# A change to a kernel

A Trainium2 kernel in raw Bass. Each change is traced through the code before it is run; then its result is given, and at the end why.

## The inputs

From the reference program:

~~~python
kernel_name = 'mk_adaln_d2_jaxref_r8_c1f089'
~~~

The reference program's inputs, by name, type and shape:

~~~text
L0_attn_x: float32 [4, 1024, 128]
L0_attn_Wq: float32 [128, 128]
L0_attn_Wk: float32 [128, 128]
L0_attn_Wv: float32 [128, 128]
L0_attn_Wo: float32 [128, 128]
L0_attn_bo: float32 [128]
L0_attn_rel_emb: float32 [32, 16]
L0_ffn_Wg: float32 [8, 128]
L0_ffn_W1: float32 [8, 256, 128]
L0_ffn_b1: float32 [8, 256]
L0_ffn_A1: float32 [8, 16, 128]
L0_ffn_B1: float32 [8, 256, 16]
L0_ffn_W2: float32 [8, 128, 256]
L0_ffn_b2: float32 [8, 128]
L0_ffn_A2: float32 [8, 16, 256]
L0_ffn_B2: float32 [8, 128, 16]
L0_ffn_W3: float32 [8, 256, 128]
L0_ffn_b3: float32 [8, 256]
L0_ffn_A3: float32 [8, 16, 128]
L0_ffn_B3: float32 [8, 256, 16]
L0_c: float32 [4, 128]
L0_wmod: float32 [128, 768]
L1_attn_Wq: float32 [128, 1024]
L1_attn_Wk: float32 [128, 1024]
L1_attn_Wv: float32 [128, 1024]
L1_attn_Wr: float32 [1024, 128]
L1_ffn_wqkv: float32 [2, 128, 1536]
L1_ffn_q_scale: float32 [2, 64]
L1_ffn_k_scale: float32 [2, 64]
L1_ffn_wo: float32 [2, 512, 128]
L1_ffn_ln_g: float32 [2, 128]
L1_ffn_ln_b: float32 [2, 128]
L1_ffn_w1: float32 [2, 128, 682]
L1_ffn_b1: float32 [2, 682]
L1_ffn_w2: float32 [2, 341, 128]
L1_ffn_b2: float32 [2, 128]
L1_c: float32 [4, 128]
L1_wmod: float32 [128, 768]
~~~

## The kernel

This version passes the check below. Parts that the changes do not touch are left out, as marked.

~~~python
import math
from contextlib import ExitStack
import numpy as np
import concourse.bass as bass
from concourse import mybir
F32 = mybir.dt.float32
F32R = mybir.dt.float32r
BF16 = mybir.dt.bfloat16
U32 = mybir.dt.uint32
ALU = mybir.AluOpType
ACT = mybir.ActivationFunctionType
AX = mybir.AxisListType.X
ds = bass.ds
P = 128
BATCH, SEQ, DIM = 4, 1024, 128
TOKENS = BATCH * SEQ
TILES = TOKENS // P
TB = SEQ // P
BANK = 512
# ... lines 20 to 25 left out
LDEPTH, LHEADS, LDH, LWIN = 2, 8, 64, 64
INNER = LHEADS * LDH
# ... lines 28 to 42 left out
    half = np.arange(0, LDH, 2, dtype=np.float32)
# ... lines 44 to 59 left out
def allocate(nc, ctx, g):
    def sb(name, shape, dt=F32):
        return ctx.enter_context(nc.sbuf_tensor(name, shape, dt))
    g.x = sb("x", [P, TILES, DIM])
    g.hT = sb("hT", [P, TOKENS])
    g.ident = sb("ident", [P, P])
    g.mod_cols = sb("mod_cols", [P, 2, 6, BATCH])
    g.gate_rows = sb("gate_rows", [P, 2, 2, BATCH, DIM])
    g.ps = ctx.enter_context(nc.psum_tensor("ps", [P, 8, BANK], F32))
# ... lines 69 to 74 left out
def setup(nc, g):
    stage_sems = []
    with ExitStack() as ctx:
        ctx.callback(give_back, nc, stage_sems)
        def sb(name, shape, dt=F32):
            return ctx.enter_context(nc.sbuf_tensor(name, shape, dt))
        def sem(name):
            return kept(nc, stage_sems, name)
# ... lines 83 to 97 left out
        loaded, bias_loaded, rel_one, silu_done, wide, mod_mm, mod_out, bias_out, stored, step = map(sem, (
            "set_loaded", "set_bias_loaded", "set_rel_one", "set_silu", "set_wide", "set_mod_mm",
            "set_mod_out", "set_bias_out", "set_stored", "set_step"))
# ... lines 101 to 187 left out
        def sem(name):
            return kept(nc, stage_sems, tag + name)
# ... lines 190 to 196 left out
        held = sem("held")
# ... lines 198 to 247 left out
def split_project(nc, g):
    stage_sems = []
    with ExitStack() as ctx:
        ctx.callback(give_back, nc, stage_sems)
        def sb(name, shape, dt=F32):
            return ctx.enter_context(nc.sbuf_tensor(name, shape, dt))
        def sem(name):
            return kept(nc, stage_sems, name)
# ... lines 256 to 319 left out
        self.rows = 32 if layer == 0 else 64
# ... lines 321 to 346 left out
    def product(self, J, s):
        if s and s - 1 < self.steps(J - 1):
            return J - 1, s - 1
        if s == 0 and self.steps(J - 2) == 8:
            return J - 2, 7
        return None, None
# ... lines 353 to 372 left out
def settle(eng, sem):
    eng.sem_inc(sem, 1)
def turns(eng, plan, turn):
    last = plan.JOBS // 4 - 1
# ... lines 377 to 385 left out
def attention(nc, g, layer):
    plan = Plan(layer)
    tag = f"a{layer}_"
    rows = plan.rows
# ... lines 390 to 393 left out
    with ExitStack() as ctx:
        ctx.callback(give_back, nc, stage_sems)
        def sb(name, shape, dt=F32):
            return ctx.enter_context(nc.sbuf_tensor(tag + name, shape, dt))
        def sem(name):
            return kept(nc, stage_sems, tag + name)
# ... lines 400 to 413 left out
        probs = [sb(f"probs{n}", [P, 2, 4, SEQ]) for n in range(2)]
        turned = [[sb(f"turned{h}{n}", [P, BANK]) for n in range(2)] for h in range(2)]
        plain_min = sb("plain_min", [P, 16])
        row_min = sb("row_min", [P, 16])
        row_sum = sb("row_sum", [P, 2, 8])
        inv_sum = sb("inv_sum", [P, 8])
        inv_wide = sb("inv_wide", [P, 4, 2, 64])
        inv_rows = sb("inv_rows", [P, BANK])
        out_T = sb("out_T", [P, BANK])
# ... lines 423 to 426 left out
        scores_done = sem("scores_done")
        plain_done = sem("plain_done")
        min_done = sem("min_done")
        probs_done = sem("probs_done")
        turn_done = [sem(f"turn_done{h}") for h in range(2)]
        turned_out = [sem(f"turned_out{h}") for h in range(2)]
        product_done = sem("product_done")
        inv_done = sem("inv_done")
        wide_done = sem("wide_done")
        out_done = sem("out_done")
# ... lines 437 to 441 left out
            v_done = sem("v_done")
# ... lines 443 to 448 left out
            v_done = sem("v_done")
        cleared = sem("cleared")
        held = {e: sem("held_" + e) for e in ("dve", "pool", "sp")}
        def unit(u):
            return u // 2, u % 2
        with nc.Block() as block:
# ... lines 455 to 628 left out
            def _(dve):
                def split(it, jj, J, key):
                    _, p, n = key
                    a, h, half = n // 4, n // 2 % 2, n % 2
# ... lines 633 to 635 left out
                    count = lambda J2: 8 * (J2 // 2 + 1) + n + 1
# ... lines 637 to 640 left out
                    if a == 0:
                        done = dve.tensor_tensor(q_stack[p % 2][1][:, h, cols], shared, hi.bitcast(F32), ALU.subtract)
                    else:
                        low = hi[64:128].bitcast(F32)
                        done = dve.tensor_tensor(k_stack[p % 2][64:128, h, cols], shared[64:128], low, ALU.subtract)
# ... lines 646 to 651 left out
                def turn(it, jj, J):
                    for s in range(8):
                        i, h = unit(s)
                        if J < JOBS:
# ... lines 656 to 658 left out
                            sc = scores_bank(s)
# ... lines 660 to 667 left out
                            if layer == 0:
                                if s == 0:
                                    wait(dve, table_done, it, jj, lambda J2: J2 // 2 + 1)
                                add = toeplitz[n][:, h, 2 * P - rest:]
                            else:
                                if s == 0 and J == 0:
                                    dve.wait_ge(cleared, 2)
                                add = causal_rows[:, 0:rest]
                            settle(dve, held["dve"])
                            dve.tensor_tensor_reduce(out=sc[:, plain:width], in0=sc[:, plain:width], in1=add, scale=1.0,
                                                     scalar=floor, op0=ALU.add, op1=ALU.min,
                                                     accum_out=row_min[:, slot:slot + 1]).then_inc(min_done, 1)
# ... lines 680 to 724 left out
            def _(act):
# ... lines 726 to 735 left out
                def turn(it, jj, J):
                    for s in range(8):
                        i, h = unit(s)
                        if 0 <= J - 1 < JOBS and s < plan.steps(J - 1):
                            wait(act, turn_done[1], it, jj, lambda J2: plan.step(J2 - 1) + s + 1)
                            wait(act, product_done, it, jj, lambda J2: plan.step(J2 - 1) + s - 1)
                            off = plan.first(J - 1, s)
                            act.activation(turned[1][s % 2][:, off:], turn_bank[1][:, off:], ACT.Copy)\
                               .then_inc(turned_out[1], 1)
                        if J < JOBS:
                            wait(act, min_done, it, jj, lambda J2: 8 * J2 + s + 1)
                            if s == 0:
                                wait(act, turn_done[1], it, jj, lambda J2: plan.step(J2 - 1))
                                wait(act, inv_done, it, jj, lambda J2: J2 - 1)
                            slot = 8 * (J % 2) + s
                            width = plan.width(J, i)
                            act.activation(probs[J % 2][:, h, i, 0:width], scores_bank(s)[:, 0:width], ACT.Exp,
                                           bias=row_min[:, slot:slot + 1], scale=-1.0,
                                           accum_out=row_sum[:, J % 2, s:s + 1]).then_inc(probs_done, 1)
                        for key in plan.items(J, s):
                            if key[0] == "prep" and key[2] >= 8:
                                wait(act, item_done, it, jj, lambda J2: plan.index["prep", J2 // 2 + 1, key[2]] + 1)
                                copy_v(it, jj, J, key)
                            if key[0] == "r":
                                wait(act, item_done, it, jj, lambda J2: plan.index["r", J2 - 1, 0] + 1)
                                wait(act, out_done, it, jj, lambda J2: J2 - 1)
                                act.activation(inv_rows[:], shared, ACT.Copy).then_inc(item_out, 1)
# ... lines 763 to 766 left out
def experts(nc, g):
# ... lines 768 to 770 left out
    with ExitStack() as ctx:
        ctx.callback(give_back, nc, stage_sems)
        def sb(name, shape, dt=F32):
            return ctx.enter_context(nc.sbuf_tensor("e_" + name, shape, dt))
        def sem(name):
            return kept(nc, stage_sems, "e_" + name)
# ... lines 777 to 784 left out
        b2 = sb("b2", [EXPERTS, DIM])
# ... lines 786 to 803 left out
        loaded, low_done, merged = sem("loaded"), sem("low_done"), sem("merged")
        logit_mm, logit_out, turn_done, route, exp_done, gate_turned, gate_out = map(sem, (
            "logit_mm", "logit_out", "turn_done", "route", "exp_done", "gate_turned", "gate_out"))
        merges = [("13", a, e) for a in range(2) for e in range(0, EXPERTS, 2)] + [("2", 0, e) for e in range(0, EXPERTS, 2)]
        with nc.Block() as block:
# ... lines 809 to 815 left out
            def _(pe):
# ... lines 817 to 827 left out
                for n, (kind, a, e) in enumerate(merges):
                    if n >= 4:
                        pe.wait_ge(merged, n - 3)
                    for j in range(2):
# ... lines 832 to 834 left out
                        else:
                            for m in range(2):
                                col = (2 * j + m) * DIM
# ... lines 838 to 860 left out
            def _(dve):
# ... lines 862 to 879 left out
                wide = [P, TILES, EXPERTS]
# ... lines 881 to 898 left out
        with nc.Block() as block:
            @block.gpsimd
            def _(pool):
                with pool.Fori(0, CHUNKS) as c:
# ... lines 903 to 905 left out
            def _(pe):
                pe.sem_inc(bias_mm, 1)
                pe.sem_inc(down_done, 2)
# ... lines 909 to 916 left out
                with pe.Fori(0, CHUNKS) as c:
                    for e in range(EXPERTS):
                        for m in range(2):
                            i = 2 * e + m
                            pe.wait_ge(hidden_done, c * EM + i + 1)
                            for n, w in enumerate((w1, w3)):
# ... lines 923 to 925 left out
                        if e == 0:
                            pe.wait_ge(bias_in, c + 1)
                            pe.wait_ge(bias_out, c + 1)
                            for t in range(4):
                                mm = pe.matmul(g.ps[:, 6, t * DIM:(t + 1) * DIM], gates_chunk[:, t * P:(t + 1) * P], b2[:],
# ... lines 931 to 936 left out
            def _(act):
                act.sem_inc(bias_out, 1)
                with act.Fori(0, CHUNKS) as c:
                    for i in range(EM):
                        act.wait_ge(up_done, c * EM + i + 1)
                        act.activation(silu[i % 2][:], g.ps[:, i % 2, :], ACT.Silu, bias=b13[:, 0, i // 2, i % 2:i % 2 + 1])\
                           .then_inc(silu_done, 1)
                        if i == 1:
                            act.wait_ge(bias_mm, c + 2)
                            act.wait_ge(gated_done, c + 1)
                            act.activation(acc[:].rearrange("p t d -> p (t d)"), g.ps[:, 6, :], ACT.Copy).then_inc(bias_out, 1)
            @block.vector
            def _(dve):
                dve.sem_inc(hidden_done, 2)
                dve.sem_inc(acc_done, 2)
                dve.sem_inc(gated_done, 1)
                def accumulate(c, e):
# ... lines 954 to 958 left out
                    for t in range(4):
                        last = dve.scalar_tensor_tensor(
                            acc[:, t, :], g.ps[:, 4 + e % 2, t * DIM:(t + 1) * DIM],
                            gates[:, ds(c * 4 + t, 1), e:e + 1].rearrange("p a e -> p (a e)"), acc[:, t, :], ALU.mult, ALU.add)
                    last.then_inc(acc_done, 1)
                with dve.Fori(0, CHUNKS) as c:
                    for e in range(EXPERTS):
                        for m in range(2):
                            i = 2 * e + m
                            dve.wait_ge(silu_done, c * EM + i + 1)
                            dve.wait_ge(down_done, c * EXPERTS + e + 1)
                            dve.scalar_tensor_tensor(hidden[e % 2][m][:], g.ps[:, 2 + i % 2, :], b13[:, 1, e, m:m + 1],
                                                     silu[i % 2][:], ALU.add, ALU.mult).then_inc(hidden_done, 1)
                        if e:
                            accumulate(c, e - 1)
                    accumulate(c, EXPERTS - 1)
                    dve.wait_ge(acc_done, c * EXPERTS + EXPERTS + 2)
                    dve.tensor_tensor(gated[:], acc[:], g.gate_rows[:, 0, 1, ds(c // 2, 1), :].to_broadcast([P, 4, DIM]),
                                      ALU.mult).then_inc(gated_done, 1)
                    dve.wait_ge(gated_done, c + 2)
                    rowsx = g.x[:, ds(c * 4, 4), :]
                    dve.tensor_tensor(rowsx, rowsx, gated[:], ALU.add).then_inc(x_done, 1)
def shifted(z, rows, b, t0, n):
    lo = t0 + (1 if rows.start else 0)
    return z[rows, ds(b, 1), ds(lo, n)].rearrange("p a t -> p (a t)")
TOP, LOW = slice(0, 64), slice(64, 128)
def local_attention(nc, g, layer):
    stage_sems = []
    with ExitStack() as ctx:
        ctx.callback(give_back, nc, stage_sems)
        def sb(name, shape, dt=F32):
            return ctx.enter_context(nc.sbuf_tensor(f"t{layer}_{name}", shape, dt))
# ... lines 991 to 1001 stand in the diff
        norm = sb("norm", [P, 16])
        inv_norm = sb("inv_norm", [P, 16])
# ... lines 1004 to 1033 stand in the diff
                for dst, src in ((w[:], g.wqkv[layer]), (wo[:], g.wo[layer]), (rot[:], g.rotary), (mask[:], g.band)):
                    sp.dma_start(dst, src).then_inc(loaded, 16)
                for n, src in enumerate((g.q_scale, g.k_scale)):
# ... lines 1037 to 1208 stand in the diff
                        d, o = slice(32 * h, 32 * h + 32), slice(32 - 32 * h, 64 - 32 * h)
                        last = dve.tensor_tensor(rot[:, :, a, 1, d], rot[:, :, a, 1, d], sc[:, o].unsqueeze(1).to_broadcast([P, TB, 32]), ALU.mult)
                    last = dve.tensor_tensor(rot[:, :, a, 0, :], rot[:, :, a, 0, :], sc.unsqueeze(1).to_broadcast([P, TB, LDH]), ALU.mult)
                last.then_inc(tables, 1)
# ... lines 1213 to 1288 stand in the diff
        ctx.callback(give_back, nc, stage_sems)
        def sb(name, shape, dt=F32):
            return ctx.enter_context(nc.sbuf_tensor(f"m{layer}_{name}", shape, dt))
        def sem(name):
            return kept(nc, stage_sems, f"m{layer}_{name}")
        CHUNKS = TOKENS // BANK
        SIZES = (P, P, LHID - 2 * P)
        w1 = sb("w1", [P, 2 * LHID])
        w1_scaled = sb("w1_scaled", [P, 2 * LHID])
        w2 = sb("w2", [P, 3, DIM])
        b1 = sb("b1", [P, 2, 3])
        cols = sb("cols", [P, 3])
        mean_of = sb("mean_of", [P, P])
        centred = sb("centred", [P, BANK])
        squares = sb("squares", [P, BANK])
        variance = sb("variance", [P, BANK])
        std = sb("std", [P, BANK])
        rstd = sb("rstd", [P, BANK])
        normed = [sb(f"normed{n}", [P, BANK]) for n in range(2)]
        gelu = [sb(f"gelu{n}", [P, BANK]) for n in range(2)]
        hidden = [sb(f"hidden{n}", [P, BANK]) for n in range(3)]
        loaded, ready, shift_mm, folded = sem("loaded"), sem("ready"), sem("shift_mm"), sem("folded")
        mean_done, centred_done, square_done, var_done, eps_done, std_done, rstd_done, normed_done = map(sem, (
            "mean_done", "centred_done", "square_done", "var_done", "eps_done", "std_done", "rstd_done", "normed_done"))
        up_done, gelu_done, hidden_done, down_done, z_done, held = map(sem, (
            "up_done", "gelu_done", "hidden_done", "down_done", "z_done", "held"))
        def unit_cols(k, j):
            start = k * LHID + j * P
            return slice(start, start + SIZES[j])
        def z_shifted(z, c):
            return z[:, ds(c // 2, 1), ds((c % 2) * BANK, BANK)].rearrange("p a t -> p (a t)")
        with nc.Block() as block:
            @block.sync
            def _(sp):
                for dst, src in ((w1[:], g.mw1[layer]), (w2[:], g.mw2[layer]), (b1[:], g.mb1[layer]), (cols[:], g.mcols[layer])):
                    sp.dma_start(dst, src).then_inc(loaded, 16)
            @block.gpsimd
            def _(pool):
                pool.memset(mean_of[:], 1.0 / DIM).then_inc(ready, 1)
            @block.tensor
            def _(pe):
                def mean(n, c):
                    pe.wait_ge(centred_done, n + 1)
                    pe.matmul(g.ps[:, 0, :], mean_of[:], z_shifted(g.zB, c), start=True, stop=True).then_inc(mean_done, 1)
                def var(n):
                    pe.wait_ge(square_done, n + 1)
                    pe.wait_ge(eps_done, n + 1)
                    pe.matmul(g.ps[:, 1, :], mean_of[:], squares[:], start=True, stop=True).then_inc(var_done, 1)
# ... lines 1337 to 1344 left out
                def down(c, u, j):
                    pe.wait_ge(hidden_done, c * 3 + j + 3)
                    if j == 0:
                        pe.wait_ge(z_done, c + 1)
                    pe.matmul(g.ps[:, 6 + u, :], w2[0:SIZES[j], j, :], hidden[j][0:SIZES[j], :], start=(j == 0),
                              stop=(j == 2)).then_inc(down_done, 1)
                pe.sem_inc(down_done, 3)
                pe.wait_ge(loaded, 64)
                pe.wait_ge(ready, 1)
# ... lines 1354 to 1361 left out
                with pe.Fori(0, CHUNKS // 2) as cc:
# ... lines 1363 to 1373 left out
            def _(act):
                def square(n):
                    act.wait_ge(centred_done, n + 2)
                    if not isinstance(n, int):
                        act.wait_ge(var_done, n)
                    act.activation(squares[:], centred[:], ACT.Square).then_inc(square_done, 1)
# ... lines 1380 to 1382 left out
                def gate(c, u, j):
                    i = 3 * u + j
                    act.wait_ge(up_done, c * 3 + j + 1)
                    rows = slice(0, SIZES[j])
# ... lines 1387 to 1399 left out
            def _(dve):
# ... lines 1401 to 1416 left out
                def norm(n, u):
# ... lines 1418 to 1423 left out
                def multiply(c, u, j):
                    i = 3 * u + j
                    rows = slice(0, SIZES[j])
# ... lines 1427 to 1430 left out
                def add(c, u):
                    dve.wait_ge(down_done, c * 3 + 6)
                    for rows in (TOP, LOW):
                        t0 = (c % 2) * BANK
                        last = dve.scalar_tensor_tensor(shifted(g.zA, rows, c // 2, t0, BANK), g.ps[rows, 6 + u, :], cols[rows, 2:3],
                                                        shifted(g.zB, rows, c // 2, t0, BANK), ALU.add, ALU.add)
                    last.then_inc(z_done, 1)
# ... lines 1438 to 1458 left out
        def sem(name):
            return kept(nc, stage_sems, "f_" + name)
# ... lines 1461 to 1492 left out
def program(nc, g, stages=("l0a", "l0f", "l1a", "l1f")):
    with ExitStack() as ctx:
# ... lines 1495 to 1514 left out
        if "l1f" in stages:
            g.zA = ctx.enter_context(nc.sbuf_tensor("zA", [P, BATCH, SEQ + 1], F32))
            g.zB = ctx.enter_context(nc.sbuf_tensor("zB", [P, BATCH, SEQ + 1], F32))
# ... lines 1518 to 1525 left out
def store(nc, g):
    stored = nc.alloc_semaphore("stored")
# ... lines 1528 to 1597 left out
~~~

## The check

Each version is built for the chip and then run in the instruction-level simulator with its race detector on. The run must end, and the outputs must be finite and agree with the reference within bounds. A version can fail by a data race, a semaphore race, a deadlock, NaN or inf, wrong values, a read of memory that it has not written, or a refusal by the build. The simulator fills memory that was never written with NaN and refuses most reads of bytes that still belong to an earlier tile.

## Change 1, to the kernel above

~~~diff
--- before.py
+++ after.py
@@ -991,11 +991,12 @@
         def sem(name):
             return kept(nc, stage_sems, f"t{layer}_{name}")
         G = 4
+        KEYS = P + LWIN
         w = sb("w", [P, 3 * INNER])
         wo = sb("wo", [P, 4, DIM])
         scale_rows = sb("scale_rows", [P, 2, LDH])
         rot = sb("rot", [P, TB, 2, 2, LDH])
-        mask = sb("mask", [P, 2, 192])
+        mask = sb("mask", [P, 2, KEYS])
         half = sb("half", [P, 16])
         h_tile = [sb(f"h_tile{n}", [P, P]) for n in range(2)]
         squares = sb("squares", [P, 2 * INNER])
@@ -1004,30 +1005,52 @@
         by_cos = sb("by_cos", [P, 16, LDH])
         by_sin = sb("by_sin", [P, 16, LDH])
         rotated = sb("rotated", [P, 16, LDH])
-        q_T = [sb(f"q_T{n}", [P, 4, P]) for n in range(2)]
-        k_T = [sb(f"k_T{n}", [P, 4, P]) for n in range(4)]
-        v = [sb(f"v{n}", [P, INNER]) for n in range(4)]
+        q_T = [[sb(f"q_T{n}{odd}", [P, 4, P]) for odd in range(2)] for n in range(2)]
+        k_ring = sb("k_ring", [P, 4, (TB + 1) * P])
+        v_ring = sb("v_ring", [P, TB + 1, INNER])
         row_min = sb("row_min", [P, 2, G])
-        row_sum = sb("row_sum", [P, 2, 2 * G])
-        inv_sum = sb("inv_sum", [P, 2 * G])
+        row_sum = sb("row_sum", [P, 2, G])
+        inv_sum = sb("inv_sum", [P, 2, G])
         probs = [sb(f"probs{n}", [P, G, 2 * P]) for n in range(2)]
         probs_T = [sb(f"probs_T{n}", [P, 2, BANK]) for n in range(2)]
-        out = sb("out", [P, INNER])
         out_T = sb("out_T", [P, 4, P])
-        loaded, ready, tables = sem("loaded"), sem("ready"), sem("tables")
-        h_done, qkv_done, square_done, v_done, sum_done, rotate_done = map(sem, (
-            "h_done", "qkv_done", "square_done", "v_done", "sum_done", "rotate_done"))
-        root_done, inv_done, pool_step, rotated_done = map(sem, ("root_done", "inv_done", "pool_step", "rotated_done"))
-        scores_done, min_done, probs_done = map(sem, ("scores_done", "min_done", "probs_done"))
-        turn_done, out5, out6 = map(sem, ("turn_done", "out5", "out6"))
-        product_done, norm_out, proj_done, sum_inv, inv_sum_done, held = map(sem, (
-            "product_done", "norm_out", "proj_done", "sum_inv", "inv_sum_done", "held"))
-        qk_banks = g.ps[:, 0:2, :].rearrange("p a n -> p (a n)")
+        h_done = sem("h_done")
+        qkv_done = sem("qkv_done")
+        square_done, v_done = sem("square_done"), sem("v_done")
+        sum_done = sem("sum_done")
+        root_done = sem("root_done")
+        floor_done, inv_done = sem("floor_done"), sem("inv_done")
+        rotate_done = sem("rotate_done")
+        pool_step = sem("pool_step")
+        rotated_done = sem("rotated_done")
+        front_done = sem("front_done")
+        q_out, k_out = sem("q_out"), sem("k_out")
+        proj_done = sem("proj_done")
+        z_done = sem("z_done")
+        scores_done = sem("scores_done")
+        min_done = sem("min_done")
+        probs_done = sem("probs_done")
+        inv_sum_done = sem("inv_sum_done")
+        scaled_done = sem("scaled_done")
+        turn_done = sem("turn_done")
+        turned5, turned6 = sem("turned5"), sem("turned6")
+        product_done = sem("product_done")
+        out_done = sem("out_done")
+        loaded, ready, tables, held = sem("loaded"), sem("ready"), sem("tables"), sem("held")
+        held_dve = sem("held_dve")
         heads_of = lambda ap: ap.rearrange("p (h d) -> p h d", d=LDH)
-        G0, BACK, G1, FRONT = range(4)
-        USES = 4 * TB
-        def use(t, k):
-            return 4 * t - 1 + k if t else (0, None, 1, 2)[k]
+        flat = lambda ap: ap.rearrange("p j t -> p (j t)")
+        def reach(eng, sem, count):
+            if not isinstance(count, int) or count > 0:
+                eng.wait_ge(sem, count)
+        def batches(eng, turn):
+            for t in range(TB):
+                turn(0, t)
+            with eng.Fori(1, BATCH) as b:
+                for t in range(TB):
+                    turn(b, t)
+        def exists(b, t, n):
+            return not isinstance(b, int) or t - n >= 0
         with nc.Block() as block:
             @block.sync
             def _(sp):
@@ -1037,172 +1060,267 @@
                     sp.dma_start(scale_rows[:, n, :], src[layer].partition_broadcast(P)).then_inc(loaded, 16)
             @block.gpsimd
             def _(pool):
-                pool.memset(half[:], 0.5)
-                for t in probs + [k_T[3], v[3]]:
-                    last = pool.memset(t[:], 0.0)
-                last.then_inc(ready, 1)
                 def take(b, t):
                     pool.tensor_copy(h_tile[t % 2][:], g.zA[:, ds(b, 1), ds(t * P, P)].rearrange("p a t -> p (a t)"))\
                         .then_inc(h_done, 1)
-                def front(n, nxt, turns_before):
-                    pool.wait_ge(sum_done, n + 1)
+                def front(n):
+                    reach(pool, sum_done, n + 1)
                     settle(pool, held)
                     pool.tensor_tensor(norm[:], norm[:], half[:], ALU.pow).then_inc(root_done, 1)
-                    if nxt is not None:
-                        pool.wait_ge(qkv_done, n + 1)
-                        take(*nxt)
-                    pool.wait_ge(rotate_done, n + 2)
+                    reach(pool, rotate_done, n + 1)
                     settle(pool, held)
-                    if turns_before is not None:
-                        pool.wait_ge(turn_done, turns_before)
-                        settle(pool, held)
+                    reach(pool, front_done, n)
+                    settle(pool, held)
                     pool.tensor_tensor(rotated[:], by_cos[:], by_sin[:], ALU.add).then_inc(pool_step, 1)
-                    pool.wait_ge(pool_step, n + 1)
-                    pool.wait_ge(inv_done, n + 1)
+                    reach(pool, pool_step, n + 1)
+                    settle(pool, held)
+                    reach(pool, inv_done, n + 1)
                     settle(pool, held)
                     pool.tensor_tensor(rotated[:], rotated[:], inv_norm[:].unsqueeze(2).to_broadcast([P, 16, LDH]),
                                        ALU.mult).then_inc(rotated_done, 1)
+                def scale(k, s):
+                    reach(pool, inv_sum_done, k + 1)
+                    settle(pool, held)
+                    pool.tensor_tensor(probs[s][:, :, P - LWIN:], probs[s][:, :, P - LWIN:],
+                                       inv_sum[:, s, :].unsqueeze(2).to_broadcast([P, G, KEYS]), ALU.mult)\
+                        .then_inc(scaled_done, 1)
                 take(0, 0)
                 take(0, 1)
-                front(0, (0, 2), None)
-                with pool.Fori(0, BATCH) as b:
-                    for t in range(TB):
-                        b2 = b if t + 3 < TB else (b + 1) % BATCH
-                        front(b * TB + t + 1, (b2, (t + 3) % TB), b * USES + use(t, G0) + 1)
+                pool.memset(half[:], 0.5)
+                for t in probs + [k_ring] + q_T[0] + q_T[1]:
+                    pool.memset(t[:], 0.0)
+                pool.memset(v_ring[:, 0, :], 0.0).then_inc(ready, 1)
+                pool.wait_ge(ready, 1)
+                front(0)
+                pool.wait_ge(qkv_done, 1)
+                take(0, 2)
+                def turn(b, t):
+                    T = b * TB + t
+                    front(T + 1)
+                    scale(2 * T, 0)
+                    reach(pool, qkv_done, T + 2)
+                    ahead = t + 3
+                    take(b if ahead < TB else (b + 1) % BATCH, ahead % TB)
+                    scale(2 * T + 1, 1)
+                batches(pool, turn)
             @block.tensor
             def _(pe):
-                pe.wait_ge(loaded, 96)
-                pe.wait_ge(ready, 1)
-                pe.sem_inc(product_done, 2)
                 def qkv(n, t):
-                    pe.wait_ge(h_done, n + 1)
-                    pe.wait_ge(rotate_done, n + 1)
-                    pe.wait_ge(v_done, n + 1)
-                    pe.wait_ge(square_done, n + 1)
+                    reach(pe, h_done, n + 1)
+                    reach(pe, rotate_done, n)
+                    reach(pe, square_done, 2 * n)
                     for a in range(3):
+                        if a == 2:
+                            reach(pe, v_done, n)
+                            reach(pe, z_done, n - 3)
                         mm = pe.matmul(g.ps[:, a, :], h_tile[t % 2][:], w[:, a * INNER:(a + 1) * INNER], start=True, stop=True)
                     mm.then_inc(qkv_done, 1)
-                def scores(b, t, s):
-                    pe.wait_ge(probs_done, b * 2 * TB + 2 * t + s + 1)
-                    pe.wait_ge(out5, b * USES + use(t, G0) + 1)
-                    pe.wait_ge(out6, b * USES + use(t, G0) + 1)
+                def scores(k, t, s):
+                    reach(pe, probs_done, k)
                     for j in range(G):
                         h = s * G + j
-                        r = slice(64 * (h % 2), 64 * (h % 2) + 64)
-                        for prev in range(2):
-                            keys = k_T[(t - 1 + prev) % 4]
-                            col = j // 2 * 2 * P + prev * P
-                            mm = pe.matmul(g.ps[:, 3 + j % 2, col:col + P], q_T[t % 2][r, h // 2, :],
-                                           keys[r, h // 2, :], start=True, stop=True)
+                        mm = pe.matmul(g.ps[:, 3 + j // 2, j % 2 * KEYS:(j % 2 + 1) * KEYS], q_T[t % 2][h % 2][:, h // 2, :],
+                                       k_ring[:, h // 2, t * P + P - LWIN:(t + 2) * P], start=True, stop=True)
                     mm.then_inc(scores_done, 1)
-                def banks_free(b, t, k):
-                    n = b * USES + use(t, k) + 1
-                    pe.wait_ge(out5, n)
-                    pe.wait_ge(out6, n)
-                def turn(b, t, s):
-                    banks_free(b, t, G0 if s == 0 else G1)
-                    pe.wait_ge(probs_done, b * 2 * TB + 2 * t + s + 2)
+                def turn_probs(k, s):
+                    reach(pe, scaled_done, k + 1)
+                    if s == 0:
+                        reach(pe, turned5, k)
+                        reach(pe, turned6, k)
                     for j in range(G):
-                        for prev in range(2):
-                            col = j * 2 * P + prev * P
-                            mm = pe.transpose(g.ps[:, 5 + col // BANK, col % BANK:col % BANK + P],
-                                              probs[s][:, j, prev * P:(prev + 1) * P], g.ident[:])
+                        for own in range(2):
+                            col = j % 2 * 2 * P + own * P
+                            mm = pe.transpose(g.ps[:, 5 + j // 2, col:col + P], probs[s][:, j, own * P:(own + 1) * P], g.ident[:])
                     mm.then_inc(turn_done, 1)
-                def product(b, t, s):
-                    n = b * USES + use(t, (G0, G1)[s]) + 2
-                    pe.wait_ge(out5, n)
-                    pe.wait_ge(out6, n)
-                    pe.wait_ge(v_done, b * TB + t + 2)
-                    if s == 0:
-                        pe.wait_ge(norm_out, b * TB + t + 1)
-                    for j in range(G):
-                        h = s * G + j
-                        for prev in range(2):
-                            col = j * 2 * P + prev * P
-                            mm = pe.matmul(g.ps[:, 7, h * LDH:(h + 1) * LDH],
-                                           probs_T[s][:, col // BANK, col % BANK:col % BANK + P],
-                                           v[(t - 1 + prev) % 4][:, h * LDH:(h + 1) * LDH], start=(prev == 0), stop=(prev == 1))
+                def product(k, t, s):
+                    reach(pe, turned5, k + 1)
+                    reach(pe, turned6, k + 1)
+                    reach(pe, out_done, k)
+                    for pair in range(2):
+                        for own in range(2):
+                            for odd in range(2):
+                                h = s * G + 2 * pair + odd
+                                col = odd * 2 * P + own * P
+                                mm = pe.matmul(g.ps[64 * odd:64 * odd + 64, 7, h // 2 * P:(h // 2 + 1) * P],
+                                               v_ring[:, t + own, h * LDH:(h + 1) * LDH], probs_T[s][:, pair, col:col + P],
+                                               start=(own == 0), stop=(own == 1), tile_position=(0, 64 * odd))
                     mm.then_inc(product_done, 1)
-                def back(b, t, at_use):
-                    pe.wait_ge(out5, b * USES + at_use + 1)
-                    pe.wait_ge(out6, b * USES + at_use + 1)
-                    pe.wait_ge(norm_out, b * TB + t + 2)
+                def project(n):
+                    reach(pe, out_done, 2 * n + 2)
+                    reach(pe, v_done, n + 4)
                     for j in range(4):
-                        mm = pe.transpose(g.ps[:, 5, j * P:(j + 1) * P], out[:, j * P:(j + 1) * P], g.ident[:])
-                    mm.then_inc(turn_done, 1)
-                    pe.wait_ge(out5, b * USES + at_use + 2)
-                    for j in range(4):
-                        mm = pe.matmul(g.ps[:, 6, 0:P], wo[:, j, :], out_T[:, j, :], start=(j == 0), stop=(j == 3))
+                        mm = pe.matmul(g.ps[:, 2, 0:P], wo[:, j, :], out_T[:, j, :], start=(j == 0), stop=(j == 3))
                     mm.then_inc(proj_done, 1)
-                def front_turn(n, free):
-                    pe.wait_ge(rotated_done, n + 1)
-                    if free is not None:
-                        banks_free(*free)
+                def front_turn(n):
+                    reach(pe, rotated_done, n + 1)
+                    reach(pe, turned5, 2 * n - 1)
+                    reach(pe, turned6, 2 * n - 1)
                     for a in range(2):
                         for j in range(4):
                             mm = pe.transpose(g.ps[:, 5 + a, j * P:(j + 1) * P],
                                               rotated[:, 8 * a + 2 * j:8 * a + 2 * j + 2, :].rearrange("p h d -> p (h d)"),
                                               g.ident[:])
-                    mm.then_inc(turn_done, 1)
+                    mm.then_inc(front_done, 1)
+                def turn(b, t):
+                    T = b * TB + t
+                    scores_at(b, t, 0)
+                    if exists(b, t, 2):
+                        project(T - 2)
+                    if exists(b, t, 1):
+                        turn_probs(2 * T - 1, 1)
+                        product(2 * T - 2, (t - 1) % TB, 0)
+                    qkv(T + 2, t + 2)
+                    scores_at(b, t, 1)
+                    turn_probs(2 * T, 0)
+                    front_turn(T + 1)
+                    if exists(b, t, 1):
+                        product(2 * T - 1, (t - 1) % TB, 1)
+                def scores_at(b, t, s):
+                    T = b * TB + t
+                    if s == 0:
+                        reach(pe, q_out, T + 1)
+                        reach(pe, k_out, T + 1)
+                    scores(2 * T + s, t, s)
+                pe.wait_ge(loaded, 96)
+                pe.wait_ge(ready, 1)
                 qkv(0, 0)
-                front_turn(0, None)
-                with pe.Fori(0, BATCH) as b:
-                    for t in range(TB):
-                        n = b * TB + t + 1
-                        scores(b, t, 0)
-                        qkv(n, t + 1)
-                        turn(b, t, 0)
-                        scores(b, t, 1)
-                        product(b, t, 0)
-                        if t:
-                            back(b, t - 1, use(t, BACK))
-                        turn(b, t, 1)
-                        front_turn(n, (b, t, FRONT))
-                        product(b, t, 1)
-                    back(b, TB - 1, USES - 1)
+                front_turn(0)
+                qkv(1, 1)
+                batches(pe, turn)
+                last = BATCH * TB - 1
+                project(last - 1)
+                pe.wait_ge(q_out, last + 2)
+                pe.wait_ge(k_out, last + 2)
+                turn_probs(2 * last + 1, 1)
+                product(2 * last, TB - 1, 0)
+                product(2 * last + 1, TB - 1, 1)
+                pe.wait_ge(z_done, last)
+                project(last)
             @block.scalar
             def _(act):
-                act.sem_inc(square_done, 1)
-                act.sem_inc(v_done, 1)
-                act.sem_inc(probs_done, 1)
-                def front(n, t):
-                    act.wait_ge(qkv_done, n + 1)
-                    if not isinstance(n, int):
-                        act.wait_ge(sum_done, n)
-                    act.activation(squares[:], qk_banks, ACT.Square).then_inc(square_done, 1)
-                    if not isinstance(n, int):
-                        act.wait_ge(product_done, n * 2 - 2)
-                    act.activation(v[t % 4][:], g.ps[:, 2, :], ACT.Copy).then_inc(v_done, 1)
-                def exps(b, t, s):
-                    i = b * 2 * TB + 2 * t + s
-                    act.wait_ge(min_done, i + 1)
-                    act.wait_ge(turn_done, b * USES + use(t, G0) + 1)
+                def square(n):
+                    reach(act, qkv_done, n + 1)
+                    reach(act, sum_done, n)
+                    for a in range(2):
+                        act.activation(squares[:, a * INNER:(a + 1) * INNER], g.ps[:, a, :], ACT.Square).then_inc(square_done, 1)
+                def take_v(n, t):
+                    reach(act, qkv_done, n + 1)
+                    act.activation(v_ring[:, t % TB + 1, :], g.ps[:, 2, :], ACT.Copy).then_inc(v_done, 1)
+                def exps(k, s):
+                    reach(act, min_done, k + 1)
+                    reach(act, turn_done, k - 1)
+                    reach(act, inv_sum_done, k - 1)
                     for j in range(G):
-                        mm = act.activation(probs[s][:, j, 64:], g.ps[:, 3 + j % 2, j // 2 * 256 + 64:j // 2 * 256 + 256], ACT.Exp,
-                                            bias=row_min[:, s, j:j + 1], scale=-1.0,
-                                            accum_out=row_sum[:, t % 2, s * G + j:s * G + j + 1])
-                    mm.then_inc(probs_done, 1)
-                def evacuate(b, at_use, dst):
-                    act.wait_ge(turn_done, b * USES + at_use + 2)
-                    act.activation(dst, g.ps[:, 6, :], ACT.Copy).then_inc(out6, 1)
-                def group_out(b, t, s):
-                    act.wait_ge(product_done, b * 2 * TB + 2 * t + s + 1)
-                    evacuate(b, use(t, (G0, G1)[s]), probs_T[s][:, 1, :])
-                flat = lambda t4: t4[:].rearrange("p j t -> p (j t)")
-                front(0, 0)
-                act.wait_ge(turn_done, 1)
-                act.activation(flat(k_T[0]), g.ps[:, 6, :], ACT.Copy).then_inc(out6, 1)
-                with act.Fori(0, BATCH) as b:
-                    for t in range(TB):
-                        exps(b, t, 0)
-                        front(b * TB + t + 1, t + 1)
-                        group_out(b, t, 0)
-                        exps(b, t, 1)
-                        group_out(b, t, 1)
-                        evacuate(b, use(t, FRONT), flat(k_T[(t + 1) % 4]))
+                        done = act.activation(probs[s][:, j, P - LWIN:], g.ps[:, 3 + j // 2, j % 2 * KEYS:(j % 2 + 1) * KEYS],
+                                              ACT.Exp, bias=row_min[:, s, j:j + 1], scale=-1.0,
+                                              accum_out=row_sum[:, s, j:j + 1])
+                    done.then_inc(probs_done, 1)
+                def evacuate(k, s):
+                    reach(act, turn_done, k + 1)
+                    reach(act, product_done, k - 1)
+                    act.activation(probs_T[s][:, 1, :], g.ps[:, 6, :], ACT.Copy).then_inc(turned6, 1)
+                def take_out(k, s):
+                    reach(act, product_done, k + 1)
+                    act.activation(flat(out_T[:, 2 * s:2 * s + 2, :]), g.ps[:, 7, 2 * s * P:2 * (s + 1) * P], ACT.Copy)\
+                       .then_inc(out_done, 1)
+                def take_k(n, t):
+                    reach(act, front_done, n + 1)
+                    t = t % TB + 1
+                    act.activation(k_ring[:, :, t * P:(t + 1) * P], g.ps[:, 6, :].rearrange("p (j t) -> p j t", j=4), ACT.Copy)\
+                       .then_inc(k_out, 1)
+                def turn(b, t):
+                    T = b * TB + t
+                    exps(2 * T, 0)
+                    if exists(b, t, 1):
+                        evacuate(2 * T - 1, 1)
+                        take_out(2 * T - 2, 0)
+                    square(T + 2)
+                    exps(2 * T + 1, 1)
+                    take_v(T + 2, t + 2)
+                    evacuate(2 * T, 0)
+                    take_k(T + 1, t + 1)
+                    if exists(b, t, 1):
+                        take_out(2 * T - 1, 1)
+                act.wait_ge(ready, 1)
+                square(0)
+                take_v(0, 0)
+                take_k(0, 0)
+                square(1)
+                take_v(1, 1)
+                batches(act, turn)
+                last = BATCH * TB - 1
+                evacuate(2 * last + 1, 1)
+                take_out(2 * last, 0)
+                take_out(2 * last + 1, 1)
             @block.vector
             def _(dve):
+                def rotate(n, t, a):
+                    reach(dve, square_done, 2 * n + 1 + a)
+                    if a == 0:
+                        reach(dve, pool_step, n)
+                    wide = [P, 8, LDH]
+                    qk = heads_of(g.ps[:, a, :])
+                    dve.tensor_tensor(by_cos[:, 8 * a:8 * a + 8, :], qk, rot[:, t % TB, a, 0, :].unsqueeze(1).to_broadcast(wide), ALU.mult)
+                    for h in range(2):
+                        d, o = slice(32 * h, 32 * h + 32), slice(32 - 32 * h, 64 - 32 * h)
+                        last = dve.tensor_tensor(by_sin[:, 8 * a:8 * a + 8, d], qk[:, :, o],
+                                                 rot[:, t % TB, a, 1, d].unsqueeze(1).to_broadcast([P, 8, 32]), ALU.mult)
+                    if a == 1:
+                        last.then_inc(rotate_done, 1)
+                def sum_squares(n):
+                    reach(dve, square_done, 2 * n + 2)
+                    dve.tensor_reduce(norm[:], heads_of(squares[:]), AX, ALU.add).then_inc(sum_done, 1)
+                def invert_norm(n):
+                    reach(dve, root_done, n + 1)
+                    reach(dve, rotated_done, n)
+                    dve.tensor_scalar(inv_norm[:], norm[:], 1e-12, None, ALU.max).then_inc(floor_done, 1)
+                    reach(dve, floor_done, n + 1)
+                    dve.reciprocal(inv_norm[:], inv_norm[:]).then_inc(inv_done, 1)
+                def mins(k, t, s):
+                    reach(dve, scores_done, k + 1)
+                    settle(dve, held_dve)
+                    for j in range(G):
+                        sc = g.ps[:, 3 + j // 2, j % 2 * KEYS:(j % 2 + 1) * KEYS]
+                        last = dve.tensor_tensor_reduce(out=sc, in0=sc, in1=mask[:, min(t, 1), :], scale=1.0, scalar=3e38,
+                                                        op0=ALU.add, op1=ALU.min, accum_out=row_min[:, s, j:j + 1])
+                    last.then_inc(min_done, 1)
+                def invert_sum(k, s):
+                    reach(dve, probs_done, k + 1)
+                    reach(dve, scaled_done, k - 1)
+                    dve.reciprocal(inv_sum[:, s, :], row_sum[:, s, :]).then_inc(inv_sum_done, 1)
+                def evacuate(k, s):
+                    reach(dve, turn_done, k + 1)
+                    reach(dve, product_done, k - 1)
+                    dve.tensor_copy(probs_T[s][:, 0, :], g.ps[:, 5, :]).then_inc(turned5, 1)
+                def take_q(n, t):
+                    reach(dve, front_done, n + 1)
+                    for odd, rows in enumerate((TOP, LOW)):
+                        last = dve.tensor_copy(flat(q_T[t % 2][odd][rows]), g.ps[rows, 5, :])
+                    last.then_inc(q_out, 1)
+                def add(n, b, t):
+                    reach(dve, proj_done, n + 1)
+                    for rows in (TOP, LOW):
+                        last = dve.tensor_tensor(shifted(g.zB, rows, b, t * P, P), shifted(g.zA, rows, b, t * P, P),
+                                                 g.ps[rows, 2, 0:P], ALU.add)
+                    last.then_inc(z_done, 1)
+                def turn(b, t):
+                    T = b * TB + t
+                    mins(2 * T, t, 0)
+                    invert_norm(T + 1)
+                    if exists(b, t, 2):
+                        add(T - 2, b if t >= 2 else b - 1, (t - 2) % TB)
+                    if exists(b, t, 1):
+                        evacuate(2 * T - 1, 1)
+                    invert_sum(2 * T, 0)
+                    rotate(T + 2, t + 2, 0)
+                    mins(2 * T + 1, t, 1)
+                    rotate(T + 2, t + 2, 1)
+                    evacuate(2 * T, 0)
+                    take_q(T + 1, t + 1)
+                    invert_sum(2 * T + 1, 1)
+                    sum_squares(T + 2)
                 dve.wait_ge(loaded, 96)
+                dve.wait_ge(ready, 1)
                 for a in range(2):
                     sc = scale_rows[:, a, :]
                     for h in range(2):
@@ -1213,76 +1331,19 @@
                 dve.wait_ge(tables, 1)
                 dve.tensor_scalar(rot[:, :, 0], rot[:, :, 0], -8.0, None, ALU.mult).then_inc(tables, 1)
                 dve.wait_ge(tables, 2)
-                dve.sem_inc(rotate_done, 1)
-                dve.sem_inc(norm_out, 1)
-                def front_sum(n, t):
-                    dve.wait_ge(square_done, n + 2)
-                    dve.tensor_reduce(norm[:], heads_of(squares[:]), AX, ALU.add).then_inc(sum_done, 1)
-                    if not isinstance(n, int):
-                        dve.wait_ge(pool_step, n)
-                    wide = [P, 8, LDH]
-                    for a in range(2):
-                        qk = heads_of(g.ps[:, a, :])
-                        dve.tensor_tensor(by_cos[:, 8 * a:8 * a + 8, :], qk, rot[:, t % TB, a, 0, :].unsqueeze(1).to_broadcast(wide), ALU.mult)
-                        for h in range(2):
-                            d, o = slice(32 * h, 32 * h + 32), slice(32 - 32 * h, 64 - 32 * h)
-                            last = dve.tensor_tensor(by_sin[:, 8 * a:8 * a + 8, d], qk[:, :, o],
-                                                     rot[:, t % TB, a, 1, d].unsqueeze(1).to_broadcast([P, 8, 32]), ALU.mult)
-                    last.then_inc(rotate_done, 1)
-                def front_inv(n):
-                    dve.wait_ge(root_done, n + 1)
-                    if not isinstance(n, int):
-                        dve.wait_ge(rotated_done, n)
-                    dve.tensor_scalar(inv_norm[:], norm[:], 1e-12, None, ALU.max).then_inc(sum_inv, 1)
-                    dve.wait_ge(sum_inv, n + 1)
-                    dve.reciprocal(inv_norm[:], inv_norm[:]).then_inc(inv_done, 1)
-                def mins(b, t, s):
-                    dve.wait_ge(scores_done, b * 2 * TB + 2 * t + s + 1)
-                    settle(dve, held)
-                    for j in range(G):
-                        sc = g.ps[:, 3 + j % 2, j // 2 * 256 + 64:j // 2 * 256 + 256]
-                        last = dve.tensor_tensor_reduce(out=sc, in0=sc, in1=mask[:, min(t, 1), :], scale=1.0, scalar=3e38,
-                                                        op0=ALU.add, op1=ALU.min, accum_out=row_min[:, s, j:j + 1])
-                    last.then_inc(min_done, 1)
-                def evacuate(b, at_use, dst):
-                    dve.wait_ge(turn_done, b * USES + at_use + 2)
-                    dve.tensor_copy(dst, g.ps[:, 5, :]).then_inc(out5, 1)
-                def group_out(b, t, s):
-                    dve.wait_ge(product_done, b * 2 * TB + 2 * t + s + 1)
-                    evacuate(b, use(t, (G0, G1)[s]), probs_T[s][:, 0, :])
-                def normalise(b, t):
-                    dve.wait_ge(probs_done, b * 2 * TB + 2 * t + 3)
-                    dve.reciprocal(inv_sum[:], row_sum[:, t % 2, :]).then_inc(inv_sum_done, 1)
-                    dve.wait_ge(product_done, b * 2 * TB + 2 * t + 4)
-                    dve.wait_ge(inv_sum_done, b * TB + t + 1)
-                    dve.tensor_tensor(heads_of(out[:]), heads_of(g.ps[:, 7, :]), inv_sum[:].unsqueeze(2).to_broadcast([P, 8, LDH]),
-                                      ALU.mult).then_inc(norm_out, 1)
-                def back(b, t, at_use):
-                    evacuate(b, at_use, out_T[:].rearrange("p j t -> p (j t)"))
-                    dve.wait_ge(proj_done, b * TB + t + 1)
-                    for rows in (TOP, LOW):
-                        last = dve.tensor_tensor(shifted(g.zB, rows, b, t * P, P), shifted(g.zA, rows, b, t * P, P),
-                                                 g.ps[rows, 6, 0:P], ALU.add)
-                    last.then_inc(out6, 1)
-                flat = lambda t4: t4[:].rearrange("p j t -> p (j t)")
-                front_sum(0, 0)
-                front_inv(0)
-                dve.wait_ge(turn_done, 1)
-                dve.tensor_copy(flat(q_T[0]), g.ps[:, 5, :]).then_inc(out5, 1)
-                with dve.Fori(0, BATCH) as b:
-                    for t in range(TB):
-                        n = b * TB + t + 1
-                        mins(b, t, 0)
-                        front_sum(n, t + 1)
-                        group_out(b, t, 0)
-                        mins(b, t, 1)
-                        if t:
-                            back(b, t - 1, use(t, BACK))
-                        front_inv(n)
-                        group_out(b, t, 1)
-                        evacuate(b, use(t, FRONT), flat(q_T[(t + 1) % 2]))
-                        normalise(b, t)
-                    back(b, TB - 1, USES - 1)
+                rotate(0, 0, 0)
+                rotate(0, 0, 1)
+                sum_squares(0)
+                invert_norm(0)
+                take_q(0, 0)
+                rotate(1, 1, 0)
+                rotate(1, 1, 1)
+                sum_squares(1)
+                batches(dve, turn)
+                last = BATCH * TB - 1
+                add(last - 1, BATCH - 1, TB - 2)
+                evacuate(2 * last + 1, 1)
+                add(last, BATCH - 1, TB - 1)
 def mlp(nc, g, layer):
     stage_sems = []
     with ExitStack() as ctx:
~~~

### Trace

1. The hunks in order.
 - Allocation: `mask` becomes KEYS = 192 wide. `q_T` has four tiles, and `k_ring` [P,4,1152] and `v_ring` [P,9,512] replace `k_T` and `v`. `row_sum` and `inv_sum` change shape, `out` goes, and the semaphores are renamed.
 - Helpers: `reach` (no wait for a static count ≤ 0), `batches`, `exists`.
 - Pool: `front`, new `scale` of `probs`, memsets moved, `take` moved.
 - PE: scores in banks 3/4 at stride 192; `turn_probs` and `front_turn` in banks 5/6; column-tiled `product` in bank 7; `project` in bank 2 (shared with v); new order and tail.
 - ACT: `square` per bank, `take_v`, `exps`, `evacuate`, `take_out`, `take_k`.
 - DVE: `rotate`, `mins`, `invert_sum`, `take_q`, `add`, tail.

2. Space. q_T grows 4096 bytes, the k and v rings 10240 each, and `out` gives back 2048: about 22.5 KB more. The stage's tiles come to about 100 KB. Beside x, hT, gate_rows, zA and zB (about 75 KB) that leaves clear room under the 208 KiB usable.

3. Are the score shapes right? `k_ring[:, h // 2, t * P + P - LWIN:(t + 2) * P]` is 192 wide, and at t=7 it ends at 1152, the ring's end. Two heads take 384 fp32 of one bank. The lhsT `q_T[t % 2][h % 2]` has 128 rows; its unused half is zeroed by the pool before `ready`, and `take_q` writes only its own half. Block 0 of both rings is zeroed, so t=0 reads written bytes.

4. Can the interleaved groups of `product` clear one another? The order is own=0 odd=0, own=0 odd=1, then own=1. Odd selects partitions 0-63 or 64-127, thus different quadrants. The Trainium skill's PSUM page says `first_mm` clears the bank only on the quadrants written, so the two open groups are independent; the next pair starts after both end. Output rows 64*odd match column tile 64*odd. The head index 2s+pair matches `out_T[:, j, :]` and `wo[:, j, :]`.

5. Does `product` read v before it is written, now that its v wait is gone? In turn T it reads tiles T-2 and T-1. The preceding `qkv(T+1)` waited `reach(pe, v_done, n)` with n=T+1, which covers tiles 0..T. For T=1, `qkv(2, 2)` waited v_done ≥ 2. Closed. Ring reuse: in turn T `take_v` writes block (t+2)%8+1, last read by tiles six and five back. `qkv_done` T+3 comes from a later PE matmul, and the TensorE page states that matmuls complete in program order.

6. Banks 5/6. `turn_probs(2T-1, 1)` has no turned wait, but `scores_at(b,t,0)` earlier waited q_out and k_out ≥ T+1, so front_turn(T) is evacuated. `turn_probs(2T, 0)` waits turned ≥ 2T, and `front_turn(T+1)` waits turned ≥ 2T+1. Each matches the preceding evacuation.

7. Banks 3/4 and probs. `scores(k)` waits probs_done k, so exp k-1 is out. `exps(k)` waits turn_done k-1 and inv_sum_done k-1, covering probs[s] and row_sum of k-2. `scale` waits inv_sum_done k+1; `invert_sum` waits scaled_done k-1. No unordered pair appears.

8. Banks 0/1 and front buffers. `rotate(n,t,a)` waits square_done 2n+1+a, so ACT has left bank a. `qkv(n)` waits rotate_done n and square_done 2n. by_cos is guarded by pool_step n, rotated by front_done n, inv_norm by rotated_done n. h_tile: in turn T the pool takes tile T+3 after qkv_done T+2, which freed that slot.

9. Does a middle turn hang? For T=10: qkv(12) needs h_done 13 (pool turn 9), rotate_done 12 and square_done 24 (turn 9), v_done 12 (2+10), z_done 9 (`add(8)` in DVE turn 10, after project(8)). project(8) needs out_done 18, but ACT has issued take_outs through k=17 by turn 9, which is 18. It also needs v_done 12, which is 2 from the preamble plus 10 turns. All met. Scores 21 need probs_done 21 from exps(20), met. ACT's take_out(18,0) needs product_done 19, issued by PE before qkv(12), met.

10. First trips. T=0: `project`, `turn_probs(-1)` and the product are omitted by `exists`. qkv(2) needs v_done 2 and z_done -1, the latter skipped. On PE, T=1 omits only project. Preamble: the pool's front(0) follows DVE's rotate(0) and sum_squares(0); front_turn(0) follows rotated_done 1. No cycle.

11. Last trips, totals. `batches` runs 8 turns for batch 0 and 3×8 in the loop, 32 in all. v_done is incremented only by `act.activation(v_ring[:, t % TB + 1, :], ...).then_inc(v_done, 1)`: `take_v(0, 0)`, `take_v(1, 1)` and one per turn, 2+32 = 34. The removed `act.sem_inc(v_done, 1)` no longer adds one.

12. PE tail with last=31. `project(last - 1)`: out_done 62 (take_out(61,1) in turn 31, met) and v_done 30+4 = 34, met exactly. Then q_out and k_out 33: preamble 1 plus 32 turns, met. turn_probs(63), product(62), product(63) are served by ACT's tail and DVE's evacuate. `pe.wait_ge(z_done, last)` is 31, met by add(30).

13. `project(last)`: out_done 64, met by take_out(63,1). Then `reach(pe, v_done, n + 4)` with n=31 gives 35. `reach` passes a positive int straight to `eng.wait_ge`. ACT has no further take_v after `batches`, so v_done stays at 34. Could another line raise it? The semaphore is this stage's own `sem("v_done")`, and its printed block shows no other increment. PE waits for ever; DVE's `add(last, ...)` waits proj_done 32 behind it.

14. Weighing. The data paths traced in steps 3 to 10 are ordered, with no earlier race or unwritten read found. The tail's wait for 35 against a total of 34 is independent of schedule. The forecast is a hang at the end of the first local attention layer.

Verdict before the run: it deadlocks (chance of passing: 4 in 100).

### Result

The version deadlocked.

~~~text
DeadlockException: Deadlock detected!
simulate(): machine quiescent with 23 timeline(s) still parked — deadlock:
  The program has branches, so an instruction said to be still to come may never run.
  Core 0: PE is stuck at I-12317 (Matmult, kernel.py:1152): t0_v_done (Sem103) is 34 and must be >= 35. Everything found on this core that adds to it has run; ACT I-12935 (Activation, kernel.py:1208) is the last in program order.
  Core 0: PL is stuck at I-13992 (EventSemaphore, just before kernel.py:73): barrier_Pool_Activation_PE_DVE_SP_gather (Sem96) is 2 and must be >= 4. SP I-14002 (Drain, just before kernel.py:1385) would add 1, but comes 1 instruction after I-13990, where SP is stuck; 37 more instructions would add to it.
  Core 0: SP is stuck at I-13990 (EventSemaphore, just af
~~~

## Trying a fix

Step 13 found this: PE parks in `project(last)`, whose `n + 4` is the 35 on t0_v_done, against 34. The guard before each bank-2 write must count the v copies issued so far: T + 2 in a turn, last + 3 throughout the tail.

~~~diff
--- before.py
+++ after.py
@@ -1148,5 +1148,4 @@
                 def project(n):
                     reach(pe, out_done, 2 * n + 2)
-                    reach(pe, v_done, n + 4)
                     for j in range(4):
                         mm = pe.matmul(g.ps[:, 2, 0:P], wo[:, j, :], out_T[:, j, :], start=(j == 0), stop=(j == 3))
@@ -1166,4 +1165,5 @@
                     scores_at(b, t, 0)
                     if exists(b, t, 2):
+                        reach(pe, v_done, T + 2)
                         project(T - 2)
                     if exists(b, t, 1):
@@ -1189,4 +1189,5 @@
                 batches(pe, turn)
                 last = BATCH * TB - 1
+                pe.wait_ge(v_done, last + 3)
                 project(last - 1)
                 pe.wait_ge(q_out, last + 2)
~~~

In turns the count is unchanged: n + 4 with n = T - 2 is T + 2. The tail waits once for 34, and no later `qkv` writes bank 2, so `project(31)` needs only that, out_done 64 and z_done 31, all supplied. `add(31)` then gets proj_done 32. No tile or semaphore is added. The remaining risk is a race or wrong value that the hang hid, in this stage or a left-out one; the recounted guards show none. Chance of passing: 90 in 100.

The patched version passed the check.

The run confirms that the targets the stage can reach let it finish, and that the hang hid no second fault that the check finds; the patched version was not run on a chip. The patch cures the fault: all 34 V copies are still awaited before the tail's `project` calls write bank 2. It gives up no overlap and no part of the change. Passing the count to `project` as an argument would also mend it.

## Why change 1 failed

The rule that decides the case is code arithmetic: a wait for at least a count can pass only if that many increments exist, and the formula that fits a steady turn runs past the total once the tail has no `take_v` beside it. Before the change the projection matmuls stood in `back` and wrote bank 6, guarded by `out6`, so they needed no `v_done`. A chip would hang too (not run): the debugging page of the Trainium skill lists unsatisfiable semaphore waits as a cause of hangs.

The trace in hindsight. The verdict before the run was right. Step 13 decided it, with the total from step 11 and the exact fit of `project(last - 1)` in step 12; all three hold when recounted. On step 13's question whether another line raises `v_done`, the message reports that everything found that adds to it has run. No step rests on a left-out line for the verdict; step 2's space estimate is settled in so far as the build went through. The patched version's pass bears out step 14: no earlier race or unwritten read was behind the hang.

To carry over. When a change to a software pipeline touches its increments, its wait targets or its peeled parts, total each semaphore's increments over preamble, loop and tail, and compare that total with the largest target the tail's last calls ask for.
